# A change to a kernel

A Trainium2 kernel in raw Bass. Each change is traced through the code before it is run; then its result is given, and at the end why.

## The inputs

From the reference program:

~~~python
kernel_name = 'mk_audio_tower_d1_tok_audfeat768_r4_c40f69'
~~~

The reference program's inputs, by name, type and shape:

~~~text
x: float32 [64, 256, 192]
L0_tok_Wq: float32 [8, 16]
L0_tok_bq: float32 [8]
L0_tok_Wkv: float32 [16, 16]
L0_tok_bkv: float32 [8]
L0_attn_Wq: float32 [192, 768]
L0_attn_Wk: float32 [192, 192]
L0_attn_Wv: float32 [192, 192]
L0_attn_Wo: float32 [768, 192]
L0_ffn_in_weight: float32 [768, 192]
L0_ffn_in_bias: float32 [768]
L0_ffn_out_weight: float32 [768, 192]
~~~

## The kernel

This version passes the check below. Parts that the changes do not touch are left out, as marked.

~~~python
from contextlib import ExitStack
import numpy as np
import concourse.bass as bass
from concourse import mybir
ALU = mybir.AluOpType
ACT = mybir.ActivationFunctionType
F32 = mybir.dt.float32
F32R = mybir.dt.float32r
BF16 = mybir.dt.bfloat16
AX_X = mybir.AxisListType.X
P = 128
D = 192
D2 = D - P
DP = 2 * P
T = 16
T2 = T // 2
# ... lines 17 to 24 stand in the diff
TOK_SCALE = float(np.float32(1.0) / np.sqrt(np.float32(D)))
# ... lines 26 to 39 stand in the diff
    cos, sin = np.cos(fr).astype(np.float32), np.sin(fr).astype(np.float32)
# ... lines 41 to 57 stand in the diff
        def sb(name, shape, dt=F32):
            return ctx.enter_context(nc.sbuf_tensor(name, shape, dt))
        def sem(name):
            return ctx.enter_context(nc.semaphore(name))
        RING = [ctx.enter_context(nc.psum_tensor(f"ring{a}", [P, 1536], F32)) for a in range(2)]
        B6 = ctx.enter_context(nc.psum_tensor("bank6", [P, 512], F32))
# ... lines 64 to 82 stand in the diff
        b_hid, wout_sb = sb("b_hid", [P, NM]), sb("wout_sb", [P, NM, D])
        x_sb = sb("x_sb", [P, 2, 2, D])
        x2_sb = sb("x2_sb", [P, 2, 2 * D2])
        qkT1, qT2, kT2 = sb("qkT1", [P, 2, DP]), sb("qT2", [P, 2, P]), sb("kT2", [P, P])
# ... lines 87 to 102 stand in the diff
        HH, HL = sb("HH", [P, 2, 2, P], F32R), sb("HL", [P, 2, 2, P], F32R)
        G, out_sb = sb("G", [P, NM, 2 * P]), sb("out_sb", [P, 2, D])
        s_const, s_w1, s_w2, s_w3 = sem("s_const"), sem("s_w1"), sem("s_w2"), sem("s_w3")
        s_scaled, s_bd, s_hi, s_lo, s_zero, s_warm = (
            sem(n) for n in ("s_scaled", "s_bd", "s_hi", "s_lo", "s_zero", "s_warm"))
        s_warm_exp, s_padded = sem("s_warm_exp"), sem("s_padded")
        pool_passed, dve_passed = sem("pool_passed"), sem("dve_passed")
        x_loaded = sem("x_loaded")
        qkT_mm, s_mm, aT_mm, h_mm = (sem(n) for n in ("qkT_mm", "s_mm", "aT_mm", "h_mm"))
        vq_mm = sem("vq_mm")
        tqk_out, s_masked, s_max = (sem(n) for n in ("tqk_out", "s_masked", "s_max"))
        t_exp, t_rcp, t_norm = sem("t_exp"), sem("t_rcp"), sem("t_norm")
# ... lines 115 to 126 stand in the diff
        spilled, filled = [sem("spilled_01"), sem("spilled_2")], [sem("filled_01"), sem("filled_2")]
        pv_mm, OT_out = sem("pv_mm"), sem("OT_out")
        y_mm, h2_out, h2_copied = sem("y_mm"), sem("h2_out"), sem("h2_copied")
        ln2_st, ln2_mv, ln2_ve, ln2_rs, hn_out = (
            sem(n) for n in ("ln2_st", "ln2_mv", "ln2_ve", "ln2_rs", "hn_out"))
        hT_mm, HH_out, HL_out = sem("hT_mm"), sem("HH_out"), sem("HL_out")
        hid_mm = sem("hid_mm")
        gelu_out = sem("gelu_out")
        ffn_mm, res_out, stored = sem("ffn_mm"), sem("res_out"), sem("stored")
# ... lines 136 to 138 left out
        def need(eng, s, value):
            if not isinstance(value, int) or value > 0:
                eng.wait_ge(s, value)
        def wait_apart(eng, passed, *waits):
            for s, v in waits:
                need(eng, s, v)
            eng.sem_inc(passed, 1)
# ... lines 146 to 155 left out
        def _(sp):
# ... lines 157 to 159 left out
            def load(n):
                for a in range(2):
                    rows = x_dram[bass.ds(2 * n + a, 1)].rearrange("o r i d -> (o r) i d")
                    sp.dma_start(x_sb[:, :, a, :], rows).then_inc(x_loaded, 16)
                    sp.dma_start(x2_sb[:, :, a * D2:(a + 1) * D2], rows[:, :, P:D]).then_inc(x_loaded, 16)
            def blocks_moved(a, q):
                for k, (s0, heads) in enumerate(PIECES):
                    c = slice(s0 * P, (s0 + heads) * P)
# ... lines 168 to 173 stand in the diff
                        sp.dma_start(ET[j * B32:(j + 1) * B32, a, c].rearrange("r (i e) -> r i e", i=NB),
# ... lines 175 to 184 left out
            def step(p, att, ffn, fin, more):
# ... lines 186 to 189 left out
                if att:
                    blocks_moved(0, p)
# ... lines 192 to 198 stand in the diff
            step(0, True, False, False, True)
# ... lines 200 to 208 left out
        def _(act):
# ... lines 210 to 212 left out
            for dst, src in ((win_raw[:, 0:HID], w_in1), (win_raw[:, HID:2 * HID], w_in2), (b_hid[:], b_in),
                             (wo_sb[:], wo.rearrange("(m r) d -> r m d", r=P)),
                             (wout_sb[:], w_out.rearrange("(m r) d -> r m d", r=P))):
                act.dma_start(dst, src).then_inc(s_w3, 16)
            act.wait_ge(s_w2, 16 * 2)
            nc.scalar.copy(WH1[:], w_raw1[:]).then_inc(s_hi, 1)
# ... lines 219 to 229 stand in the diff
                    for s in range(REP * g, REP * (g + 1)):
                        last = nc.scalar.activation(E[:, a, s * P:(s + 1) * P], RING[a][:, s * P:(s + 1) * P], ACT.Exp,
                                                    bias=m_neg[:, a, s:s + 1], accum_out=e_sum[:, a, s:s + 1])
                    last.then_inc(exp_out, 1)
                def heads_out(a, q):
                    for b, c in enumerate((slice(0, 512), slice(512, DQ))):
                        heads = (c.stop - c.start) // P
                        act.wait_ge(pv_mm, 4 * q + 2 * a + b + 1)
                        nc.scalar.copy(OT[:, a, c].rearrange("p (h i c) -> p h i c", h=heads, i=NB),
                                       RING[a][:, c].rearrange("p (i h c) -> p h i c", h=heads, i=NB)).then_inc(OT_out, 1)
                def tok_vq(i):
                    act.wait_ge(vq_mm, 2 * n + i + 1)
                    for k, (dst, bias) in enumerate(((t_v, bias_rows[:, 1:2]), (t_q, bias_sc[:]))):
                        r0 = (i ^ k) * (P // 2)
                        rows = slice(r0, r0 + P // 2)
                        nc.scalar.activation(dst[rows], TOK_VQ[i][rows].rearrange("p (a d) -> p a d", a=2),
                                             ACT.Identity, bias=bias[rows]).then_inc(vq_out, 1)
# ... lines 247 to 266 stand in the diff
                                             accum_out=t_sum[:, a:a + 1]).then_inc(t_exp, 1)
                    act.wait_ge(t_rcp, n + 1)
# ... lines 269 to 287 stand in the diff
                        nc.scalar.copy(F2S[:], win_raw[:, HID:2 * HID]).then_inc(s_hi, 1)
# ... lines 289 to 295 stand in the diff
            run(act, step)
        @block.gpsimd
        def _(pool):
# ... lines 299 to 301 left out
            def step(p, att, tok, ffn, fin):
                n = p + 1
                def rstd2(done, a):
                    wait_apart(pool, pool_passed, (ln2_mv, done))
                    nc.gpsimd.tensor_scalar(ve2[:, a:a + 1], mv2[:, a, 1:2], EPS, None, ALU.add).then_inc(ln2_ve, 1)
# ... lines 307 to 318 stand in the diff
                    pool.wait_ge(rcp_out, 6 * q + 3 * a + k + 1)
# ... lines 320 to 346 stand in the diff
            run(pool, step)
        @block.vector
        def _(dve):
# ... lines 350 to 367 left out
            def ffn_lo():
                dve.wait_ge(s_hi, 4)
                nc.vector.tensor_tensor(FL1[:], win_raw[:, 0:HID], FH1[:].bitcast(F32), ALU.subtract).then_inc(s_lo, 1)
                nc.vector.tensor_tensor(F2S[D2:P, :], win_raw[D2:P, HID:2 * HID], F2S[D2:P, :].bitcast(F32),
                                        ALU.subtract).then_inc(s_lo, 1)
            def stats(src, st, mv, a, s_st, s_mv, done):
                nc.vector.bn_stats(st[:, a, :], src[:, a, :]).then_inc(s_st, 1)
                wait_apart(dve, dve_passed, (s_st, done))
                nc.vector.bn_aggr(mv[:, a, :], st[:, a, :]).then_inc(s_mv, 1)
            def normalise(src, mean_var, rs, dst, a):
                nc.vector.tensor_scalar(dst[:, a, 0:D], src[:, a, :], mean_var[:, a, 0:1], rs[:, a:a + 1],
                                        ALU.subtract, ALU.mult)
                return nc.vector.tensor_scalar(dst[:, a, D:DP], src[:, a, P:D], mean_var[:, a, 0:1], rs[:, a:a + 1],
# ... lines 381 to 414 stand in the diff
                        dve.wait_ge(sc_mm, 6 * p + 3 * a + k + 1)
                        nc.vector.tensor_reduce(
                            m_neg[:, a, REP * g:REP * (g + 1)],
                            RING[a][:, 512 * g:512 * (g + 1)].rearrange("p (h k) -> p h k", k=P),
                            AX_X, ALU.max, negate=True).then_inc(max_out, 1)
# ... lines 420 to 429 left out
                def sums_inverted(a, k, q):
                    g = GROUPS[k]
                    dve.wait_ge(exp_out, 6 * q + 3 * a + k + 1)
                    own = slice(REP * g, REP * (g + 1))
# ... lines 434 to 440 stand in the diff
                def ffn_result():
                    dve.wait_ge(ffn_mm, 2 * (p - 1))
                    need(dve, stored, 32 * (p - 2))
                    dve.wait_ge(h2_copied, p - 1)
# ... lines 445 to 457 stand in the diff
                        dve.wait_ge(s_bd, 5)
                    nc.vector.tensor_tensor(qkT1[:], TOK_QK.rearrange("p (a c) -> p a c", a=2),
                                            bqk_row[:].rearrange("p (o c) -> p o c", o=1).broadcast_to([P, 2, DP]), ALU.add)
                    for a in range(2):
                        own = slice(a * D2, (a + 1) * D2)
# ... lines 463 to 470 stand in the diff
                    dve.wait_ge(s_mm, n + 1)
                    nc.vector.tensor_tensor(t_s[:], TOK_S.rearrange("p (a c) -> p a c", a=2),
                                            smask[:].rearrange("p (o c) -> p o c", o=1).broadcast_to([P, 2, P]),
                                            ALU.add).then_inc(s_masked, 1)
                    dve.wait_ge(s_masked, n + 1)
                    nc.vector.tensor_reduce(t_neg[:], t_s[:], AX_X, ALU.max, negate=True).then_inc(s_max, 1)
# ... lines 477 to 531 stand in the diff
                    need(dve, xT_mm, n)
                    for a in range(2):
                        normalise(h_next, mv1, rs1, xn, a).then_inc(xn_out, 1)
                if att:
                    sums_inverted(1, 1, p)
                    blocks_turned(1, 0, p)
                    sums_inverted(1, 2, p)
# ... lines 539 to 550 stand in the diff
            run(dve, step)
        @block.tensor
        def _(pe):
            def group(out_ap, terms):
                for i, (lhsT, rhs) in enumerate(terms):
                    last = nc.tensor.matmul(out_ap, lhsT, rhs, start=(i == 0), stop=(i == len(terms) - 1))
                return last
# ... lines 558 to 608 stand in the diff
                                                ((2, last_4[:, :, 0:2]), (2, last_4[:, :, 2:4])))):
                        pe.wait_ge(filled[b], 64 * (2 * q + a + 1))
# ... lines 611 to 626 stand in the diff
                            c = slice(m * P, (m + 1) * P)
# ... lines 628 to 650 left out
                def tok_vq():
                    need(pe, h2_out, 2 * p - 1)
                    for i, bank in enumerate(TOK_VQ):
                        nc.tensor.matmul(bank, bd_vqv[:, i:i + 2].rearrange("p b c -> p (b c)"),
                                         x_sb[:, i].rearrange("p a d -> p (a d)"), start=True, stop=True).then_inc(vq_mm, 1)
                def tok_scores():
                    if isinstance(p, int) and p == -1:
                        pe.wait_ge(s_padded, 2)
                    pe.wait_ge(tqk_out, n + 1)
                    pe.wait_ge(vq_out, 4 * n + 4)
                    for a in range(2):
                        last = group(TOK_S[:, a * P:(a + 1) * P], (
# ... lines 663 to 670 stand in the diff
                    for a in range(2):
                        last = nc.tensor.transpose(TOK_AT[:, a * P:(a + 1) * P], t_a[:, a, :], ident[:])
                    last.then_inc(aT_mm, 1)
                def tok_h():
                    pe.wait_ge(aT_out, n + 1)
                    for a in range(2):
                        last = nc.tensor.matmul(TOK_H[:, a * D:(a + 1) * D], t_aT[:, a, :], t_v[:, a, :],
                                                start=True, stop=True)
                    last.then_inc(h_mm, 1)
# ... lines 680 to 692 stand in the diff
                        for a in range(2):
                            last = nc.tensor.transpose(B7[:, (2 * c + a) * P:(2 * c + a + 1) * P],
                                                       hn[:, a, c * P:(c + 1) * P], ident[:])
                    last.then_inc(hT_mm, 1)
                def output(a, q):
# ... lines 698 to 708 left out
                    last.then_inc(y_mm, 1)
                if first == "tok":
                    pe.wait_ge(s_bd, 5)
                if first == "att":
                    pe.wait_ge(s_lo, 2)
# ... lines 714 to 752 stand in the diff
                    probs_v(0, p)
                if tok:
                    x_turned()
                if att:
                    output(0, p)
# ... lines 758 to 764 stand in the diff
        "w_tok": np.tile(np.concatenate([tok_Wq.T, tok_Wkv.T], axis=1), (P // T, 1)),
        "b_tok": np.tile(np.stack([tok_bq, tok_bkv], axis=1), (P // T2, 1)),
        "bq_row": np.tile(tok_bq[None, :], (P, P // T2)),
# ... lines 768 to 791 left out
~~~

## The check

Each version is built for the chip and then run in the instruction-level simulator with its race detector on. The run must end, and the outputs must be finite and agree with the reference within bounds. A version can fail by a data race, a semaphore race, a deadlock, NaN or inf, wrong values, a read of memory that it has not written, or a refusal by the build. The simulator fills memory that was never written with NaN and refuses most reads of bytes that still belong to an earlier tile.

## Change 1, to the kernel above

~~~diff
--- before.py
+++ after.py
@@ -17,8 +17,10 @@
 NH, NKV, HD = 12, 3, 64
 REP = NH // NKV
 DQ, DKV = NH * HD, NKV * HD
-BANKW = 384
-HALF = HD // 2
+NW = DQ + 2 * P + DKV
+V_COLS = slice(NW - DP, NW)
+V_OF = DP - DKV
+PROJ = (3, 0, 1, 2)
 HID = 768
 NM = HID // P
 SCALE = float(np.float32((HD * 4 / 12) ** -0.5))
@@ -26,14 +28,15 @@
 EPS = 1e-5
 HEADS = (0, 4, 1, 5, 2, 6, 3, 7, 8, 10, 9, 11)
 SLOT = {h: h if h < 8 else (8, 9, 10, 11)[h - 8] for h in range(NH)}
-SCORE_ORDER = (8, 4, 9, 5, 0, 6, 1, 7, 2, 10, 3, 11)
+SCORE_ORDER = (0, 4, 1, 5, 8, 6, 9, 7, 2, 10, 3, 11)
 BANK_ENDS = (7, 3, 11)
 GROUPS = (1, 0, 2)
-GELUS = (1, 0, 2)
 B32 = 32
 NB = P // B32
 PIECES = ((0, 8), (8, 4))
 NEG = -1e30
+HEAD_ROWS = [16 * r + i + 32 * u for r in range(2) for u in range(2) for i in range(16)]
+SWAP = [(i + 16) % 32 for i in range(32)]
 def const_tables():
     inv = (1.0 / np.power(np.float32(10000.0), np.arange(0, HD, 2, dtype=np.float32) / np.float32(HD))).astype(np.float32)
     fr = np.outer(np.arange(P, dtype=np.float32), inv).astype(np.float32)
@@ -41,17 +44,18 @@
     row = np.arange(P)
     token = (row + P // 2) % P
     blk = (token[:, None] // T2 == row[None, :] // T2)
+    def lanes(low, high, factor):
+        rows = (np.concatenate([low, high], 1)[token] * np.float32(factor)).astype(np.float32).T[HEAD_ROWS]
+        return np.concatenate([rows, rows], 0)
     return {
         "ident": np.eye(P, dtype=np.float32),
-        "rope_c": np.concatenate([cos, cos], 1)[token],
-        "rope_s": np.concatenate([sin, -sin], 1)[token],
-        "rope_qc": (np.concatenate([cos, cos], 1)[token] * np.float32(SCALE)).astype(np.float32),
-        "rope_qs": (np.concatenate([sin, -sin], 1)[token] * np.float32(SCALE)).astype(np.float32),
+        "rope_kc": lanes(cos, cos, 1.0), "rope_ks": lanes(sin, -sin, 1.0),
+        "rope_qc": lanes(cos, cos, SCALE), "rope_qs": lanes(sin, -sin, SCALE),
         "score_mask": np.where(blk, 0.0, NEG).astype(np.float32),
         "block_ones": (row[:, None] // T == np.arange(P // 2)[None, :] // T2).astype(np.float32),
     }
 def program(nc, x, w_tok, b_tok, bq_row, w_att1, w_att2, wo, w_in1, w_in2, b_in, w_out,
-            c_ident, c_rope_c, c_rope_s, c_rope_qc, c_rope_qs, c_mask, c_blk, out):
+            c_ident, c_rope_kc, c_rope_ks, c_rope_qc, c_rope_qs, c_mask, c_blk, out):
     NSEQ = x.shape[0]
     NP = NSEQ // 2
     with ExitStack() as ctx:
@@ -64,19 +68,20 @@
         B7 = ctx.enter_context(nc.psum_tensor("bank7", [P, 512], F32))
         TOK_QK, TOK_REST = RING[1][:, 0:512], RING[1][:, 512:512 + DP]
         TOK_VQ = (B7[:, 0:2 * D], RING[1][:, 1024:1024 + 2 * D])
-        TOK_S, TOK_AT, TOK_H = B7[:, 0:DP], RING[0][:, 1024:1024 + DP], RING[0][:, 1024:1024 + 2 * D]
-        HIDDEN = (B6[:], RING[0][:, 1024:1536], RING[1][:, 512:1024])
+        TOK_S, TOK_AT, TOK_H = RING[1][:, 512 + DP:1024], B7[:, 0:DP], B7[:, 0:2 * D]
+        HIDDEN = (RING[0][:, 1024:1536], B6[:], RING[1][:, 512:1024])
         ATT_Y = RING[1][:, 1024:1024 + D]
-        ident, rope_c, rope_s = sb("ident", [P, P]), sb("rope_c", [P, HD]), sb("rope_s", [P, HD])
-        rope_qc, rope_qs = sb("rope_qc", [P, HD]), sb("rope_qs", [P, HD])
+        V_MM = RING[0][:, 1024:1536].rearrange("p (a c) -> p a c", a=2)
+        ident = sb("ident", [P, P])
+        rope_kc, rope_ks, rope_qc, rope_qs = (sb(n, [P, P]) for n in ("rope_kc", "rope_ks", "rope_qc", "rope_qs"))
         smask, blk = sb("smask", [P, P]), sb("blk", [P, P // 2])
         half_neg, warm = sb("half_neg", [P, 2]), sb("warm", [P, 2])
         wrep = sb("wrep", [P, 3, T2])
         bd_qk, bd_vqv = sb("bd_qk", [P, P]), sb("bd_vqv", [P, 3, P // 2])
         bqk_row, bias_rows = sb("bqk_row", [P, DP]), sb("bias_rows", [P, 2])
         bias_sc = sb("bias_sc", [P, 1])
-        w_raw1, w_raw2 = sb("w_raw1", [P, 1152]), sb("w_raw2", [P, 1152])
-        WH1, WL1, W2S = (sb(n, [P, 1152], F32R) for n in ("WH1", "WL1", "W2S"))
+        w_raw1, w_raw2 = sb("w_raw1", [P, NW]), sb("w_raw2", [P, NW])
+        WH1, WL1, W2S = (sb(n, [P, NW], F32R) for n in ("WH1", "WL1", "W2S"))
         wo_sb = sb("wo_sb", [P, NM, D])
         win_raw = sb("win_raw", [P, 2 * HID])
         FH1, FL1, F2S = (sb(n, [P, HID], F32R) for n in ("FH1", "FL1", "F2S"))
@@ -87,16 +92,15 @@
         t_q = sb("t_q", [P, 2, D])
         t_s, t_e, t_a, t_aT = (sb(n, [P, 2, P]) for n in ("t_s", "t_e", "t_a", "t_aT"))
         t_neg, t_sum, t_rs = (sb(n, [P, 2]) for n in ("t_neg", "t_sum", "t_rs"))
-        t_v, h_next, h_cur = (sb(n, [P, 2, D]) for n in ("t_v", "h_next", "h_cur"))
+        t_v, h_next = sb("t_v", [P, 2, D]), sb("h_next", [P, 2, D])
+        h_cur, h_wait = [sb("h_cur0", [P, D]), sb("h_cur1", [P, D])], sb("h_wait", [P, D])
         st1, mv1, ve1, rs1 = sb("st1", [P, 2, 6]), sb("mv1", [P, 2, 2]), sb("ve1", [P, 2]), sb("rs1", [P, 2])
         xn = sb("xn", [P, 2, DP])
-        XH, XL = sb("XH", [P, 2, DP], F32R), sb("XL", [P, 2, DP], F32R)
-        rot_c, rot_s = sb("rot_c", [P, 2, DQ + DKV]), sb("rot_s", [P, 2, DQ + DKV])
-        q_tok, k_tok = sb("q_tok", [P, 2, DQ]), sb("k_tok", [P, 2, DP])
-        qkT = sb("qkT", [P, 2, DQ + DP])
+        XH, XL = sb("XH", [P, 2, 2, P], F32R), sb("XL", [P, 2, 2, P], F32R)
+        rot_c, rot_s, qkT = (sb(n, [P, 4, 2, 2, P]) for n in ("rot_c", "rot_s", "qkT"))
         m_neg, e_sum, e_rcp = (sb(n, [P, 2, NH]) for n in ("m_neg", "e_sum", "e_rcp"))
         E, EB, ET = (sb(n, [P, 2, NH * P]) for n in ("E", "EB", "ET"))
-        v_tok, OT = sb("v_tok", [P, 2, DKV]), sb("OT", [P, 2, DQ])
+        v_tok, v_late, OT = sb("v_tok", [P, 2, DKV]), sb("v_late", [P, DKV]), sb("OT", [P, 2, DQ])
         h2, h2_kept = sb("h2", [P, 2, D]), sb("h2_kept", [P, 2, D])
         st2, mv2, ve2, rs2 = sb("st2", [P, 2, 6]), sb("mv2", [P, 2, 2]), sb("ve2", [P, 2]), sb("rs2", [P, 2])
         hn = sb("hn", [P, 2, DP])
@@ -115,12 +119,12 @@
         aT_out, vq_out, h_out = sem("aT_out"), sem("vq_out"), sem("h_out")
         ln1_st, ln1_mv, ln1_ve, ln1_rs, xn_out = (
             sem(n) for n in ("ln1_st", "ln1_mv", "ln1_ve", "ln1_rs", "xn_out"))
-        h_kept = sem("h_kept")
+        h_kept = [sem("h_kept0"), sem("h_kept1")]
+        h_moved = sem("h_moved")
         xT_mm, XH_out, XL_out = sem("xT_mm"), sem("XH_out"), sem("XL_out")
-        qkv_mm = sem("qkv_mm")
-        rot_out = sem("rot_out")
-        v_out, q_out, k_out = sem("v_out"), sem("q_out"), sem("k_out")
-        qT_mm, qT_out = sem("qT_mm"), sem("qT_out")
+        qk_mm, v_mm = sem("qk_mm"), sem("v_mm")
+        rot_out, sin_out, q_out = sem("rot_out"), sem("sin_out"), sem("q_out")
+        v_out, v_kept = sem("v_out"), sem("v_kept")
         sc_mm, low_mm, max_out, exp_out = sem("sc_mm"), sem("low_mm"), sem("max_out"), sem("exp_out")
         rcp_out, prob_out = sem("rcp_out"), sem("prob_out")
         blocks_out = sem("blocks_out")
@@ -168,6 +172,8 @@
                     sp.wait_ge(blocks_out, 6 * q + 3 * a + 2 + k)
                     need(sp, filled[k], 64 * (2 * (q - 1) + a + 1))
                     sp.dma_start(spill[a, :, c], EB[:, a, c]).then_inc(spilled[k], 16)
+                for k, (s0, heads) in enumerate(PIECES):
+                    c = slice(s0 * P, (s0 + heads) * P)
                     need(sp, pv_mm, 4 * (q - 1) + 2 * a + k + 1)
                     sp.wait_ge(spilled[k], 16 * (2 * q + a + 1))
                     for j in range(NB):
@@ -192,7 +198,7 @@
                 if fin:
                     store(p - 2)
             load(0)
-            for dst, src in ((smask, c_mask), (ident, c_ident), (rope_c, c_rope_c), (rope_s, c_rope_s),
+            for dst, src in ((smask, c_mask), (ident, c_ident), (rope_kc, c_rope_kc), (rope_ks, c_rope_ks),
                              (rope_qc, c_rope_qc), (rope_qs, c_rope_qs)):
                 sp.dma_start(dst[:], src).then_inc(s_const, 16)
             step(-1, False, False, False, True)
@@ -219,11 +225,6 @@
             nc.scalar.copy(W2S[:], w_raw2[:]).then_inc(s_hi, 1)
             def step(p, att, tok, ffn, fin):
                 n = p + 1
-                def qk_turned(a):
-                    for b in range(2):
-                        c = slice(512 * b, 512 * (b + 1))
-                        act.wait_ge(qT_mm, 4 * p + 2 * a + b + 1)
-                        nc.scalar.copy(qkT[:, a, c], RING[a][:, c]).then_inc(qT_out, 1)
                 def score_exp(a, k):
                     g = GROUPS[k]
                     act.wait_ge(max_out, 6 * p + 3 * a + k + 1)
@@ -247,20 +248,11 @@
                 if att:
                     act.wait_ge(s_warm_exp, p + 1)
                     nc.scalar.activation(warm[:, 1:2], half_neg[:, 0:1], ACT.Exp).then_inc(s_warm_exp, 1)
-                    qk_turned(0)
                 if tok:
                     if isinstance(p, int) and p == -1:
                         act.wait_ge(s_scaled, 4)
                     tok_vq(0)
                     tok_vq(1)
-                if att:
-                    score_exp(0, 0)
-                if ffn:
-                    heads_out(1, p - 1)
-                if att:
-                    score_exp(0, 1)
-                    score_exp(0, 2)
-                if tok:
                     act.wait_ge(s_max, n + 1)
                     for a in range(2):
                         nc.scalar.activation(t_e[:, a, :], t_s[:, a, :], ACT.Exp, bias=t_neg[:, a:a + 1],
@@ -269,19 +261,26 @@
                     for a in range(2):
                         nc.scalar.activation(t_a[:, a, :], t_e[:, a, :], ACT.Copy,
                                              scale=t_rs[:, a:a + 1]).then_inc(t_norm, 1)
+                if att:
+                    score_exp(0, 0)
+                if tok:
                     act.wait_ge(aT_mm, n + 1)
                     nc.scalar.copy(t_aT[:].rearrange("p a c -> p (a c)"), TOK_AT).then_inc(aT_out, 1)
                 if ffn:
+                    heads_out(1, p - 1)
+                if att:
+                    score_exp(0, 1)
+                    score_exp(0, 2)
+                if ffn:
                     act.wait_ge(hT_mm, p)
                     nc.scalar.copy(HH[:].rearrange("p c a t -> p (c a t)"), B7[:]).then_inc(HH_out, 1)
                 if att:
-                    qk_turned(1)
-                    for g in range(NKV):
-                        score_exp(1, g)
+                    for k in range(NKV):
+                        score_exp(1, k)
                     heads_out(0, p)
                 if tok:
                     act.wait_ge(xT_mm, n + 1)
-                    nc.scalar.copy(XH[:].rearrange("p a c -> p (a c)"), B7[:]).then_inc(XH_out, 1)
+                    nc.scalar.copy(XH[:].rearrange("p c a t -> p (c a t)"), B7[:]).then_inc(XH_out, 1)
                     if isinstance(p, int) and p == -1:
                         act.wait_ge(s_w3, 16 * 5)
                         nc.scalar.copy(FH1[:], win_raw[:, 0:HID]).then_inc(s_hi, 1)
@@ -289,7 +288,7 @@
                 if ffn:
                     act.wait_ge(s_warm, p)
                     nc.scalar.activation(warm[:, 0:1], warm[:, 0:1], ACT.Gelu).then_inc(s_warm, 1)
-                    for m in (2 * j + i for j in GELUS for i in range(2)):
+                    for m in range(NM):
                         act.wait_ge(hid_mm, 3 * (p - 1) + m // 2 + 1)
                         nc.scalar.activation(G[:, m, :], HIDDEN[m // 2][:, (m % 2) * DP:(m % 2 + 1) * DP], ACT.Gelu,
                                              bias=b_hid[:, m:m + 1]).then_inc(gelu_out, 1)
@@ -307,12 +306,14 @@
                     pool.wait_ge(ln2_ve, done)
                     nc.gpsimd.tensor_tensor(rs2[:, a:a + 1], ve2[:, a:a + 1], half_neg[:, 0:1],
                                             ALU.pow).then_inc(ln2_rs, 1)
-                def turned_in(a):
-                    need(pool, qT_mm, 4 * (p - 1) + 2 * a + 2)
-                    for b in range(2):
-                        pool.wait_ge(rot_out, 6 * p + 3 * a + b + 1)
-                        c = slice(b * BANKW, (b + 1) * BANKW)
-                        nc.gpsimd.tensor_tensor(q_tok[:, a, c], rot_c[:, a, c], rot_s[:, a, c],
+                def rotated(a):
+                    need(pool, sc_mm, 6 * (p - 1) + 3 * a + 3)
+                    for i, b in enumerate(PROJ):
+                        pool.wait_ge(rot_out, 4 * p + i + 1)
+                        sin = (rope_ks if b == 3 else rope_qs)[:].rearrange("p (o t) -> p o t", o=1).broadcast_to([P, 2, P])
+                        nc.gpsimd.tensor_tensor(rot_s[:, b, :, a], rot_s[:, b, :, a], sin, ALU.mult).then_inc(sin_out, 1)
+                        pool.wait_ge(sin_out, 8 * p + 4 * a + i + 1)
+                        nc.gpsimd.tensor_tensor(qkT[:, b, :, a], rot_c[:, b, :, a], rot_s[:, b, :, a],
                                                 ALU.add).then_inc(q_out, 1)
                 def probs(a, k, q):
                     g = GROUPS[k]
@@ -320,27 +321,33 @@
                     e = E[:, a, 512 * g:512 * (g + 1)].rearrange("p (h k) -> p h k", h=REP)
                     r = e_rcp[:, a, REP * g:REP * (g + 1)].rearrange("p (h o) -> p h o", o=1).broadcast_to([P, REP, P])
                     nc.gpsimd.tensor_tensor(e, e, r, ALU.mult).then_inc(prob_out, 1)
-                if att:
-                    turned_in(0)
                 if ffn:
                     rstd2(2 * p - 1, 0)
                 if att:
-                    for g in range(NKV):
-                        probs(0, g, p)
-                if ffn:
-                    rstd2(2 * p, 1)
-                if att:
-                    turned_in(1)
-                    wait_apart(pool, pool_passed, (h2_out, 2 * p))
-                    nc.gpsimd.tensor_copy(h_cur[:], h_next[:]).then_inc(h_kept, 1)
-                if ffn:
-                    wait_apart(pool, pool_passed, (h2_out, 2 * p), (res_out, p - 1))
-                    nc.gpsimd.tensor_copy(h2_kept[:], h2[:]).then_inc(h2_copied, 1)
+                    wait_apart(pool, pool_passed, (h2_out, 2 * p - 1), (h_out, p + 1))
+                    nc.gpsimd.tensor_copy(h_cur[0][:], h_next[:, 0, :]).then_inc(h_kept[0], 1)
+                    nc.gpsimd.tensor_copy(h_wait[:], h_next[:, 1, :]).then_inc(h_moved, 1)
+                    rotated(0)
+                    rotated(1)
+                    wait_apart(pool, pool_passed, (v_out, p + 1), (pv_mm, 4 * p))
+                    nc.gpsimd.tensor_copy(v_late[:], v_tok[:, 1]).then_inc(v_kept, 1)
+                    probs(0, 0, p)
+                    probs(0, 1, p)
                 if tok:
                     wait_apart(pool, pool_passed, (ln1_mv, 2 * n + 2))
                     nc.gpsimd.tensor_scalar(ve1[:], mv1[:, :, 1], EPS, None, ALU.add).then_inc(ln1_ve, 1)
                     pool.wait_ge(ln1_ve, n + 1)
                     nc.gpsimd.tensor_tensor(rs1[:], ve1[:], half_neg[:], ALU.pow).then_inc(ln1_rs, 1)
+                if att:
+                    probs(0, 2, p)
+                if ffn:
+                    rstd2(2 * p, 1)
+                if att:
+                    wait_apart(pool, pool_passed, (h2_out, 2 * p), (h_moved, p + 1))
+                    nc.gpsimd.tensor_copy(h_cur[1][:], h_wait[:]).then_inc(h_kept[1], 1)
+                if ffn:
+                    wait_apart(pool, pool_passed, (h2_out, 2 * p), (res_out, p - 1))
+                    nc.gpsimd.tensor_copy(h2_kept[:], h2[:]).then_inc(h2_copied, 1)
                 if att:
                     for k in range(NKV):
                         probs(1, k, p)
@@ -381,34 +388,21 @@
                                                ALU.subtract, ALU.mult)
             def step(p, att, tok, ffn, fin):
                 n = p + 1
-                def rotate(a, banks):
-                    if banks[0] == 0:
-                        need(dve, q_out, 4 * (p - 1) + 2 * a + 2)
-                    for b in banks:
-                        heads = 6 if b < 2 else NKV
-                        src = RING[a][:, 512 * b:512 * b + heads * HD]
-                        c = slice(b * BANKW, b * BANKW + heads * HD)
-                        dve.wait_ge(qkv_mm, 6 * p + 3 * a + b + 1)
-                        cos_t, sin_t = (rope_qc, rope_qs) if b < 2 else (rope_c, rope_s)
-                        cos = cos_t[:].rearrange("p (o d) -> p o d", o=1).broadcast_to([P, heads, HD])
-                        sin = sin_t[:].rearrange("p (o t d) -> p o t d", o=1, t=2).broadcast_to([P, heads, 2, HALF])
-                        nc.vector.tensor_tensor(rot_c[:, a, c].rearrange("p (h d) -> p h d", d=HD),
-                                                src.rearrange("p (h d) -> p h d", d=HD), cos, ALU.mult)
-                        nc.vector.tensor_tensor(rot_s[:, a, c].rearrange("p (h t d) -> p h t d", t=2, d=HALF),
-                                                src.rearrange("p (h t d) -> p h t d", t=2, d=HALF)[:, :, ::-1, :],
-                                                sin, ALU.mult).then_inc(rot_out, 1)
-                def keys_added(a):
-                    need(dve, qT_mm, 4 * (p - 1) + 2 * a + 2)
-                    dve.wait_ge(rot_out, 6 * p + 3 * a + 3)
-                    c = slice(DQ, DQ + 2 * HD)
-                    nc.vector.tensor_tensor(k_tok[:, a, 0:2 * HD], rot_c[:, a, c], rot_s[:, a, c], ALU.add)
-                    c = slice(DQ + 2 * HD, DQ + DKV)
-                    kc, ks = (r[:, a, c].rearrange("p (o d) -> p o d", o=1).broadcast_to([P, 2, HD]) for r in (rot_c, rot_s))
-                    nc.vector.tensor_tensor(k_tok[:, a, 2 * HD:].rearrange("p (o d) -> p o d", o=2),
-                                            kc, ks, ALU.add).then_inc(k_out, 1)
-                def v_out_of_psum(a):
-                    need(dve, pv_mm, 4 * (p - 1) + 2 * a + 2)
-                    nc.vector.tensor_copy(v_tok[:, a], RING[a][:, 1024 + DKV:1024 + 2 * DKV]).then_inc(v_out, 1)
+                def rotate(i):
+                    b = PROJ[i]
+                    if i == 0:
+                        need(dve, q_out, 8 * p)
+                    dve.wait_ge(qk_mm, 4 * p + i + 1)
+                    src = RING[0][:, 512 * (i % 2):512 * (i % 2 + 1)]
+                    cos = (rope_kc if b == 3 else rope_qc)[:].rearrange("p (o t) -> p o t", o=1).broadcast_to([P, 4, P])
+                    nc.vector.tensor_tensor(rot_c[:, b].rearrange("p c a t -> p (c a) t"),
+                                            src.rearrange("p (x t) -> p x t", t=P), cos, ALU.mult)
+                    nc.vector.stream_shuffle(rot_s[:, b].rearrange("p c a t -> p (c a t)"), src, SWAP).then_inc(rot_out, 1)
+                def v_out_of_psum():
+                    need(dve, v_kept, p)
+                    need(dve, pv_mm, 4 * (p - 1) + 2)
+                    dve.wait_ge(v_mm, p + 1)
+                    nc.vector.tensor_copy(v_tok[:], V_MM[:, :, V_OF:DP]).then_inc(v_out, 1)
                 def key_max(a, which):
                     for k in which:
                         g = GROUPS[k]
@@ -434,7 +428,7 @@
                     nc.vector.reciprocal(e_rcp[:, a, own], e_sum[:, a, own]).then_inc(rcp_out, 1)
                 def attention_added(a, done):
                     dve.wait_ge(y_mm, done)
-                    nc.vector.tensor_tensor(h2[:, a, :], ATT_Y, h_cur[:, a, :], ALU.add).then_inc(h2_out, 1)
+                    nc.vector.tensor_tensor(h2[:, a, :], ATT_Y, h_cur[a][:], ALU.add).then_inc(h2_out, 1)
                 def attention_stats(a, done):
                     dve.wait_ge(h2_out, done)
                     stats(h2, st2, mv2, a, ln2_st, ln2_mv, done)
@@ -445,13 +439,9 @@
                     nc.vector.tensor_tensor(out_sb[:], B6[:, 0:2 * D].rearrange("p (a d) -> p a d", a=2), h2_kept[:],
                                             ALU.add).then_inc(res_out, 1)
                 if att:
-                    rotate(0, (0, 1, 2))
-                    keys_added(0)
-                    v_out_of_psum(0)
-                if ffn:
-                    dve.wait_ge(ln2_rs, 2 * p - 1)
-                    need(dve, hT_mm, p - 1)
-                    normalise(h2, mv2, rs2, hn, 0).then_inc(hn_out, 1)
+                    rotate(0)
+                    rotate(1)
+                    rotate(2)
                 if tok:
                     dve.wait_ge(qkT_mm, n + 1)
                     if isinstance(p, int) and p == -1:
@@ -463,8 +453,12 @@
                         nc.vector.tensor_tensor(qT2[own, a, :], TOK_REST[own, 0:P], bqk_row[own, 0:P], ALU.add)
                     nc.vector.tensor_copy(kT2[:], TOK_REST[:, P:DP]).then_inc(tqk_out, 1)
                 if att:
-                    key_max(0, (0, 1, 2))
-                    sums_inverted(0, 0, p)
+                    rotate(3)
+                    v_out_of_psum()
+                if ffn:
+                    dve.wait_ge(ln2_rs, 2 * p - 1)
+                    need(dve, hT_mm, p - 1)
+                    normalise(h2, mv2, rs2, hn, 0).then_inc(hn_out, 1)
                 if tok:
                     if isinstance(p, int) and p == -1:
                         dve.wait_ge(s_const, 16 * 6)
@@ -477,55 +471,55 @@
                     if isinstance(p, int) and p == -1:
                         attention_lo()
                 if att:
-                    blocks_turned(0, 0, p)
-                    sums_inverted(0, 1, p)
-                if ffn:
-                    attention_added(1, 2 * p)
-                if att:
-                    sums_inverted(0, 2, p)
-                if ffn:
-                    attention_stats(1, 2 * p)
-                if att:
-                    blocks_turned(0, 1, p)
+                    key_max(0, (0,))
                 if tok:
                     dve.wait_ge(t_exp, 2 * n + 2)
                     nc.vector.reciprocal(t_rs[:], t_sum[:]).then_inc(t_rcp, 1)
                 if att:
-                    rotate(1, (0,))
+                    key_max(0, (1, 2))
+                    sums_inverted(0, 0, p)
+                    blocks_turned(0, 0, p)
+                if isinstance(p, int) and p == 0:
+                    ffn_lo()
+                if tok:
+                    dve.wait_ge(h_mm, n + 1)
+                    need(dve, h_moved, n)
+                    nc.vector.tensor_tensor(h_next[:], TOK_H.rearrange("p (a d) -> p a d", a=2), t_q[:],
+                                            ALU.add).then_inc(h_out, 1)
+                if att:
+                    sums_inverted(0, 1, p)
+                if tok:
+                    dve.wait_ge(h_out, n + 1)
+                    for a in range(2):
+                        nc.vector.bn_stats(st1[:, a, :], h_next[:, a, :]).then_inc(ln1_st, 1)
+                    wait_apart(dve, dve_passed, (ln1_st, 2 * n + 2))
+                    for a in range(2):
+                        nc.vector.bn_aggr(mv1[:, a, :], st1[:, a, :]).then_inc(ln1_mv, 1)
+                if ffn:
+                    dve.wait_ge(h_kept[1], p)
+                    attention_added(1, 2 * p)
+                if att:
+                    sums_inverted(0, 2, p)
+                if ffn:
+                    attention_stats(1, 2 * p)
+                if att:
+                    blocks_turned(0, 1, p)
+                    key_max(1, (0,))
                     blocks_turned(0, 2, p)
-                    rotate(1, (1, 2))
-                    keys_added(1)
                 if ffn:
                     dve.wait_ge(ln2_rs, 2 * p)
                     normalise(h2, mv2, rs2, hn, 1).then_inc(hn_out, 1)
                 if att:
-                    v_out_of_psum(1)
-                if fin:
-                    ffn_result()
-                if isinstance(p, int) and p == 0:
-                    ffn_lo()
-                if tok:
-                    dve.wait_ge(h_mm, n + 1)
-                    need(dve, h_kept, n)
-                    nc.vector.tensor_tensor(h_next[:], TOK_H.rearrange("p (a d) -> p a d", a=2), t_q[:],
-                                            ALU.add).then_inc(h_out, 1)
+                    key_max(1, (1,))
                 if ffn:
                     dve.wait_ge(HH_out, p)
                     nc.vector.tensor_tensor(HL[:].rearrange("p c a t -> p (c a t)"), B7[:],
                                             HH[:].rearrange("p c a t -> p (c a t)").bitcast(F32),
                                             ALU.subtract).then_inc(HL_out, 1)
-                if att:
-                    key_max(1, (0,))
-                if tok:
-                    dve.wait_ge(h_out, n + 1)
-                    for a in range(2):
-                        nc.vector.bn_stats(st1[:, a, :], h_next[:, a, :]).then_inc(ln1_st, 1)
-                    wait_apart(dve, dve_passed, (ln1_st, 2 * n + 2))
-                    for a in range(2):
-                        nc.vector.bn_aggr(mv1[:, a, :], st1[:, a, :]).then_inc(ln1_mv, 1)
-                if att:
-                    key_max(1, (1, 2))
-                if att:
+                if fin:
+                    ffn_result()
+                if att:
+                    key_max(1, (2,))
                     sums_inverted(1, 0, p)
                 if tok:
                     dve.wait_ge(ln1_rs, n + 1)
@@ -539,12 +533,12 @@
                     blocks_turned(1, 1, p)
                 if tok:
                     dve.wait_ge(XH_out, n + 1)
-                    nc.vector.tensor_tensor(XL[:].rearrange("p a c -> p (a c)"), B7[:],
-                                            XH[:].rearrange("p a c -> p (a c)").bitcast(F32),
+                    nc.vector.tensor_tensor(XL[:].rearrange("p c a t -> p (c a t)"), B7[:],
+                                            XH[:].rearrange("p c a t -> p (c a t)").bitcast(F32),
                                             ALU.subtract).then_inc(XL_out, 1)
                 if att:
                     blocks_turned(1, 2, p)
-                    dve.wait_ge(h_kept, p + 1)
+                    dve.wait_ge(h_kept[0], p + 1)
                     need(dve, h2_copied, p)
                     attention_added(0, 2 * p + 1)
                     attention_stats(0, 2 * p + 1)
@@ -558,51 +552,61 @@
             def step(p, att, tok, ffn, fin):
                 n = p + 1
                 first = {-1: "tok", 0: "att", 1: "ffn"}.get(p) if isinstance(p, int) else None
-                def qkv(a, banks=range(3)):
-                    x1h, x2h, x1l, x2l = XH[:, a, 0:P], XH[:, a, P:DP], XL[:, a, 0:P], XL[:, a, P:DP]
-                    for b in banks:
-                        c = slice(b * BANKW, (b + 1) * BANKW)
-                        if b == 2 and a == 0 and fin:
-                            pe.wait_ge(gelu_out, 6 * (p - 2) + 2)
-                        if b == 2 and a == 1:
-                            need(pe, h2_out, 2 * p)
-                        group(RING[a][:, 512 * b:512 * b + BANKW],
-                              ((x1h, WH1[:, c]), (x1h, WL1[:, c]), (x1l, WH1[:, c]),
-                               (x2h, W2S[:, c]), (x2l, W2S[:, c]))).then_inc(qkv_mm, 1)
-                def qk_turned(a):
-                    for t in range(8):
-                        if t in (0, 3):
-                            pe.wait_ge(q_out, 4 * p + 2 * a + t // 3 + 1)
-                        if t == 6:
-                            pe.wait_ge(k_out, 2 * p + a + 1)
-                        src = q_tok[:, a, t * P:(t + 1) * P] if t < 6 else k_tok[:, a, (t - 6) * P:(t - 5) * P]
-                        last = nc.tensor.transpose(RING[a][:, t * P:(t + 1) * P], src, ident[:])
-                        if t % 4 == 3:
-                            last.then_inc(qT_mm, 1)
-                def ffn_second(a, q):
-                    for m in range(NM):
+                def qk_projected(i):
+                    b = PROJ[i]
+                    if i == 0:
+                        pe.wait_ge(XH_out, p + 1)
+                    else:
+                        need(pe, rot_out, 4 * p + i - 1 if i > 1 else 0)
+                    xh, xl = ([t[:, c].rearrange("p a t -> p (a t)") for c in range(2)] for t in (XH, XL))
+                    for half in range(2):
+                        c = slice((2 * b + half) * P, (2 * b + half + 1) * P)
+                        for k, (w, r) in enumerate(((WH1, xh[0]), (WL1, xh[0]), (W2S, xh[1]), (WH1, xl[0]), (W2S, xl[1]))):
+                            if i == 0 and half == 0 and k == 3:
+                                pe.wait_ge(XL_out, p + 1)
+                            last = nc.tensor.matmul(RING[0][:, 512 * (i % 2) + half * DP:512 * (i % 2) + (half + 1) * DP],
+                                                    w[:, c], r, start=(k == 0), stop=(k == 4))
+                    last.then_inc(qk_mm, 1)
+                def v_projected():
+                    if fin:
+                        pe.wait_ge(gelu_out, 6 * (p - 2) + 2)
+                    for a in range(2):
+                        last = group(V_MM[:, a], [(t[:, k, a], w[:, V_COLS]) for t, k, w in
+                                                  ((XH, 0, WH1), (XH, 0, WL1), (XH, 1, W2S), (XL, 0, WH1), (XL, 1, W2S))])
+                    last.then_inc(v_mm, 1)
+                def ffn_second(a, q, ms=range(NM)):
+                    for m in ms:
                         if m == 0:
                             pe.wait_ge(gelu_out, 6 * q + 6)
                         last = nc.tensor.matmul(B6[:, a * D:(a + 1) * D], G[:, m, a * P:(a + 1) * P], wout_sb[:, m, :],
                                                 start=(m == 0), stop=(m == NM - 1))
-                    last.then_inc(ffn_mm, 1)
+                    if NM - 1 in ms:
+                        last.then_inc(ffn_mm, 1)
                 def scores(a):
-                    pe.wait_ge(qT_out, 4 * p + 2 * a + 2)
-                    pe.wait_ge(v_out, 2 * p + a + 1)
+                    pe.wait_ge(q_out, 8 * p + 4 * a + 4)
+                    if a == 0:
+                        pe.wait_ge(v_out, p + 1)
+                    elif tok:
+                        pe.wait_ge(s_masked, n + 1)
                     for h in SCORE_ORDER:
+                        if a == 1 and h == 8:
+                            need(pe, h2_out, 2 * p)
                         t, half = divmod(HEADS.index(h), 2)
                         if h == 10:
                             pe.wait_ge(low_mm, 2 * p + a + 1)
-                        rows, s, k0 = slice(half * HD, (half + 1) * HD), SLOT[h], DQ + (P if h >= 8 else 0)
-                        last = nc.tensor.matmul(RING[a][:, s * P:(s + 1) * P], qkT[rows, a, t * P:(t + 1) * P],
-                                                qkT[rows, a, k0:k0 + P], start=True, stop=True)
+                        rows, s = slice(half * HD, (half + 1) * HD), SLOT[h]
+                        last = nc.tensor.matmul(RING[a][:, s * P:(s + 1) * P], qkT[rows, t // 2, t % 2, a],
+                                                qkT[rows, 3, h // 8, a], start=True, stop=True)
                         if h in BANK_ENDS:
                             last.then_inc(sc_mm, 1)
                         if h == 9:
                             last.then_inc(low_mm, 1)
                 def probs_v(a, q):
                     if tok and a == 1:
-                        pe.wait_ge(tqk_out, n + 1)
+                        pe.wait_ge(s_masked, n + 1)
+                    if a == 1:
+                        pe.wait_ge(v_kept, q + 1)
+                    v = v_tok[:, 0] if a == 0 else v_late[:]
                     first_8 = ET[:, a, 0:8 * P].rearrange("p (i h c) -> p i h c", i=NB, h=8)
                     last_4 = ET[:, a, 8 * P:NH * P].rearrange("p (i h c) -> p i h c", i=NB, h=4)
                     for b, halves in enumerate((((0, first_8[:, :, 0:4]), (1, first_8[:, :, 4:8])),
@@ -611,16 +615,16 @@
                         n_cols = (512, 256)[b]
                         for k, (g, src) in enumerate(halves):
                             last = nc.tensor.matmul(RING[a][k * HD:(k + 1) * HD, 512 * b:512 * b + n_cols],
-                                                    v_tok[:, a, g * HD:(g + 1) * HD], src.rearrange("p i h c -> p i (h c)"),
+                                                    v[:, g * HD:(g + 1) * HD], src.rearrange("p i h c -> p i (h c)"),
                                                     start=True, stop=True)
                         last.then_inc(pv_mm, 1)
                 def ffn_first():
                     pe.wait_ge(HH_out, p)
                     for j, bank in enumerate(HIDDEN):
-                        if j == 0:
+                        if j == 0 and att:
+                            pe.wait_ge(exp_out, 6 * p + 3)
+                        if j == 1:
                             need(pe, res_out, p - 1)
-                        if j == 1 and tok:
-                            pe.wait_ge(h_out, n + 1)
                         if j == 2 and att:
                             pe.wait_ge(exp_out, 6 * p + 3 + GROUPS.index(1) + 1)
                         for m in (2 * j, 2 * j + 1):
@@ -663,8 +667,6 @@
                             (qkT1[:, a, 0:P], qkT1[:, a, P:DP]), (qT2[:, a], kT2[:])))
                     last.then_inc(s_mm, 1)
                 def tok_probs_turned():
-                    if att:
-                        pe.wait_ge(exp_out, 6 * p + 3)
                     if first == "tok":
                         pe.wait_ge(s_const, 16 * 6)
                     pe.wait_ge(t_norm, 2 * n + 2)
@@ -680,13 +682,14 @@
                 def x_turned():
                     for a in range(2):
                         pe.wait_ge(xn_out, 2 * n + a + 1)
-                        nc.tensor.transpose(B7[:, a * DP:a * DP + P], xn[:, a, 0:P], ident[:])
-                        last = nc.tensor.transpose(B7[:, a * DP + P:(a + 1) * DP], xn[:, a, P:DP], ident[:])
+                        for c in range(2):
+                            last = nc.tensor.transpose(B7[:, (2 * c + a) * P:(2 * c + a + 1) * P],
+                                                       xn[:, a, c * P:(c + 1) * P], ident[:])
                     last.then_inc(xT_mm, 1)
                 def hn_turned():
                     pe.wait_ge(hn_out, 2 * p)
                     if tok:
-                        pe.wait_ge(s_masked, n + 1)
+                        pe.wait_ge(h_out, n + 1)
                     else:
                         pe.wait_ge(XL_out, NP)
                     for c in range(2):
@@ -714,39 +717,37 @@
                 if first == "ffn":
                     pe.wait_ge(s_lo, 4)
                 if att:
-                    pe.wait_ge(XH_out, p + 1)
-                    pe.wait_ge(XL_out, p + 1)
-                    qkv(0)
+                    qk_projected(0)
+                    qk_projected(1)
+                    qk_projected(2)
                 if tok:
                     tok_qk()
+                    tok_vq()
+                if att:
+                    qk_projected(3)
+                    v_projected()
+                if tok:
+                    tok_scores()
+                if att:
+                    scores(0)
+                if ffn:
+                    probs_v(1, p - 1)
+                if tok:
+                    tok_probs_turned()
                 if fin:
                     ffn_second(0, p - 2)
-                if att:
-                    qk_turned(0)
-                if tok:
-                    tok_vq()
-                if att:
-                    scores(0)
-                if ffn:
-                    probs_v(1, p - 1)
-                if tok:
-                    tok_scores()
+                if tok:
+                    tok_h()
                 if ffn:
                     output(1, p - 1)
                 if att:
-                    qkv(1)
+                    scores(1)
                 if fin:
-                    ffn_second(1, p - 2)
-                if tok:
-                    tok_probs_turned()
-                if att:
-                    qk_turned(1)
-                if tok:
-                    tok_h()
+                    ffn_second(1, p - 2, range(4))
                 if ffn:
                     hn_turned()
-                if att:
-                    scores(1)
+                if fin:
+                    ffn_second(1, p - 2, range(4, NM))
                 if ffn:
                     ffn_first()
                 if att:
@@ -758,7 +759,9 @@
             run(pe, step)
 def laid_out(x, tok_Wq, tok_bq, tok_Wkv, tok_bkv, Wq, Wk, Wv, Wo, in_weight, in_bias, out_weight):
     order = [h * HD + d for h in HEADS for d in range(HD)]
-    w_att = np.concatenate([Wq[:, order], Wk, Wv], axis=1)
+    turned = [h * HD + d for h in HEADS for d in HEAD_ROWS]
+    keys = [h * HD + d for h in (0, 1, 2, 2) for d in HEAD_ROWS]
+    w_att = np.concatenate([Wq[:, turned], Wk[:, keys], Wv], axis=1)
     w_in = in_weight.T
     return {
         "x": x,
~~~

### Trace

1. Diff hunks, in order.
- Constants: `NW` = 768+256+192 = 1216, `V_COLS` = 960:1216, `V_OF` = 64, `PROJ`, new `SCORE_ORDER`, `HEAD_ROWS`, `SWAP`; `GELUS` goes.
- Rope tables become [128,128], head dimension on partitions.
- PSUM map: `TOK_S` to RING[1] columns 768:1024 (bank 4), `TOK_AT`/`TOK_H` to B7, `HIDDEN` to (R0 bank 2, B6, bank 4), new `V_MM` in R0 bank 2.
- SBUF: `q_tok`, `k_tok` go; `h_wait`, `v_late` come; `XH`/`XL`, `rot_c`, `rot_s`, `qkT` reshaped.
- Semaphores: `qk_mm`, `v_mm`, `sin_out`, `v_kept`, `h_moved`, `h_kept[0/1]`.
- SP: both spills before both fills.
- ACT, Pool, DVE and PE step bodies reordered; the q/k projection now arrives transposed; `ffn_second(0, p-2)` moves below `probs_v(1, p-1)`.
- Host: weight columns permuted.

2. Layout. `HEAD_ROWS` gives d = 0..15, 32..47, 16..31, 48..63, and `SWAP` exchanges 16-row halves of each 32, so d meets d±32, with `lanes(sin, -sin)` keeping the old signs. `qkT[rows, t // 2, t % 2, a]`: head 4 has index 1, so t=0, upper rows. Its key is block 3, c=0, upper rows, key head 1. Heads 8 to 11 use c=1, key head 2 in both halves. `V_MM[:, :, 64:256]` is exactly the 192 V columns. Values agree.

3. Legality and space. The shuffle reads one PSUM bank into SBUF on VectorE, and the Trainium skill's VectorE page lists STREAM_SHUFFLE with PSUM operands at 1×. Pool touches only SBUF. Projection outputs are 256 columns in one bank. Space shrinks: 8192 bytes leave with `q_tok`/`k_tok`, while rope (+1024), weights (+1280), rot (+1024), `h_wait` and `v_late` (+1536) add less.

4. Projection ring. i=0 writes bank 0, i=1 bank 1, i=2 bank 0 after `rot_out` ≥ 4p+1, i=3 bank 1 after 4p+2. `rot_out` sits on the shuffle, the second reader. `rotate(0)` needs `q_out` 8p, eight adds per step, so `rot_c`/`rot_s` are free. Do Pool's rope reads lack a `s_const` wait? DVE waited for 16*6 in step -1 and `rot_out` carries that order.

5. Score order. Bank 2 takes 8 and 9 (lower rows), then 10 and 11 (upper rows). `low_mm` is raised at 9 and waited for at 10, so two row tiles do not share the bank at once. Ends 7, 3, 11 match `GROUPS` = (1, 0, 2).

6. `v_late`, `h_wait`. Pool copies `v_late` after `pv_mm` 4p, when `probs_v(1, p-1)` has finished; PE waits `v_kept` q+1. `v_tok` is rewritten after `v_kept` p and `pv_mm` 4p-2. `h_next` is rewritten after `h_moved` p+1; `h_cur[1]` after `h2_out` 2p. Each reader has its wait.

7. B7 in a middle step: VQ, then AT after `vq_out`, H after `aT_out`, hn after `h_out`. The XL read precedes VQ through `XL_out` p+1. Closed.

8. Deadlock? Pool stops at `pv_mm` 4p, which needs only `scores(0)` and `s_masked`. DVE's `blocks_turned(0, 0)` follows. `scores(1)` waits `h2_out` 2p at head 8; DVE raises it after `sums_inverted(0, 1)`. `ffn_result` follows both halves of `ffn_second(1)`; `res_out` then frees `ffn_first` j=1. The printed chain advances. Splitting `ffn_second(1)` leaves its B6 group intact, since only B7 is written between.

9. Bank 4 across steps. It holds `HIDDEN[2]`, which ACT reads in the last two Gelus (m=4, 5) at the end of a step, incrementing `gelu_out` to 6(p-1)+6. Who next writes bank 4? In a tok step it is `tok_qk`, whose waits are in omitted lines; that step is not judged here. In the tail, without tok, it is `probs_v(1, p-1)`: b=1 writes `RING[a][..., 512 * b:512 * b + n_cols]`, columns 512:768, bank 4.

10. Which wait orders that write after the Gelus? Previously `ffn_second(0, p - 2)` stood ahead of `probs_v(1, p - 1)`, and its m=0 has `pe.wait_ge(gelu_out, 6 * q + 6)`. The change puts `ffn_second(0, p - 2)` after it.

Take p = NP: no sequence is left to project, so att and tok are off, with ffn and fin on. PE skips the projections, `v_projected` and `scores`, and goes straight to `probs_v(1, NP-1)`. Its waits: `if tok and a == 1` is false; `v_kept` ≥ NP; `filled[0]` and `filled[1]`.

Could these imply the Gelus of sequence NP-2, run by ACT in step NP-1? `v_kept` comes from Pool early in step NP-1. `filled` comes from SP after `spilled`, `pv_mm` and `blocks_out`; `blocks_out` comes from DVE after the probabilities, and those after `exp_out`. The exps precede the Gelus in ACT's stream. PE's closing `output(0, NP-1)` needs `heads_out(0)`, also before the Gelus. Nothing reaches `gelu_out`.

11. Could p = NP-1 be safe instead? `v_projected` waits only `6 * (p - 2) + 2`, which covers m=0 and 1, R0 bank 2. The `q_out` and `v_out` chains run through DVE and Pool without touching `gelu_out`. With fin on and tok off, bank 4 is exposed there too when NP is at least 3. `probs_v(1)` writes both row halves of columns 512:768 in the very bytes that Gelu m=4 reads.

12. Other banks under the same move. Bank 3's exps are ordered by `heads_out(0)` through `OT_out`. R0 bank 2 at p = NP is written by `ffn_first`, after `ffn_second` and its full Gelu wait. B6 likewise. Only bank 4 lost its order.

13. Weighing. The layout, counts and slot reuse hold; no deadlock shows. The one fault is the unordered pair: ACT's Gelu read of RING[1] bank 4 and PE's `probs_v(1)` write in the tail steps. The Trainium skill's PSUM page treats a TensorE write beside a ScalarE read of one bank and quadrant as a collision. The DMA fill may in practice land after the Gelus, so values could stay right, yet no semaphore says so and a race detector should report it. Expected: a data race.

Verdict before the run: it fails with a data race (chance of passing: 14 in 100).

### Result

The version failed with a data race.

~~~text
PsumBankConflict: PSUM bank conflict (core 0): PE WRITE(ring1) and the earlier Activation READ(ring1) both use PSUM bank 4, partitions 0-31, and nothing orders them: the earlier instruction is Activation instruction #1468 and engine PE is only synchronized with Activation instructions through #1464.
Prior Instruction I-640 : ACT Activation wait:S[hid_mm]>=R[Activation_tmp_635] out=[dt.float32@G_set+1280:[[1536, 128], [1, 256]]] in=[dt.float32@ring1_set+768:[[1536, 128], [1, 256]], dt.float32@b_hid_set+5:[[6, 128], [1, 1]], 1, 0] func=ActivationFunctionType.Gelu  update:S[gelu_out]++1
Current Instruction I-2352 :  PE Matmult wait:S[filled_2]>=3968 out=[dt.float32@ring1_set+512:[[1536, 64], [1, 256]]] in=[dt.float32@ET_set+2560:[[3072, 128], [128, 4], [1, 64]], dt.float32@v_late_set+128:[[192, 128], [1, 64]]] start_tensor_calc=True stop_tensor_calc=True tile_size=(128, 64) tile_position=(0, 0) 
~~~

## Trying a fix

Steps 9 to 11 found it: `ring1_set+768` with `b_hid_set+5` is Gelu m=5, and the write is `probs_v(1, 30)`, since 3968 = 64 * 62. Activation #1464 fits m=1, `v_projected`'s count. The write needs `gelu_out` at 6 * q; `probs_v` covers both tail steps.

~~~diff
--- before.py
+++ after.py
@@ -607,4 +607,5 @@
                     if a == 1:
                         pe.wait_ge(v_kept, q + 1)
+                        need(pe, gelu_out, 6 * q)
                     v = v_tok[:, 0] if a == 0 else v_late[:]
                     first_8 = ET[:, a, 0:8 * P].rearrange("p (i h c) -> p i h c", i=NB, h=8)
~~~

For `probs_v(1, q)` the last Gelus in bank 4 belong to sequence q-1, whose sixth increment brings `gelu_out` to 6 * q; q = 0 needs no wait. ACT runs them a step earlier, after `hid_mm` matmuls that PE has already issued, so no cycle arises. Later increments need this step's `ffn_first`, behind the wait, so the count stays ordered. The remaining risk is a second fault in the tail or in left-out lines. Chance of passing: 85 in 100.

The patched version passed the check.

The pass confirms that `gelu_out` at 6 * q orders the pair; the patched version was not run on a chip. It cures the fault and keeps the later place of `ffn_second(0, p - 2)`. With tok on, the wait repeats an order that `s_masked` already gives. In the tail it also holds back the b = 0 matmuls into bank 3; inside the loop at b = 1 it would hold only bank 4's. That place was not tried.

## Why change 1 failed

Deciding rule, from the Trainium skill's PSUM page: two engines on one bank and quadrant need an order, even on different columns. Before the change, `pe.wait_ge(gelu_out, 6 * q + 6)` in `ffn_second(0, p - 2)` stood ahead of `probs_v(1, p - 1)` and gave 6 * 29 + 6 = 180, all six Gelus. On a chip an overlap is an error with wrong reads; whether the timings overlap is not run.

The trace in hindsight. Step 10 decided it, with step 11 giving the reported step: `v_projected` has run there, so the failure is met in the step that still attends, before the p = NP case that step 10 walks first. Step 11 names Gelu m=4; the reported read is m = 5, whose bytes the write does not touch, so the shared bank alone raises it.

Step 8 is false at "which needs only `scores(0)` and `s_masked`": `probs_v` also waits for `v_kept` and `filled`.

Step 12's bank 3 argument rests on left-out lines of `output`; step 13's "may in practice land after" is a guess. In the tok steps, printed lines order the write of `probs_v`: it waits for `s_masked`, `tok_scores` before it needs `vq_out`, and ACT raises that after the earlier Gelus. The write of `tok_qk`, which step 9 leaves open, comes before those waits, and its own waits stand in left-out lines. The patched version's pass leaves no simulator objection to them.

To carry over. When a block is moved later on an engine, list the waits inside it and check every access of that engine that it now follows, also in tail steps where optional blocks that imply the same order are off, comparing PSUM accesses by bank and quadrant rather than by bytes.
